# A change to a kernel

A Trainium2 kernel in Tile. Each change is traced through the code before it is run; then its result is given, and at the end why.

## The inputs

From the reference program:

~~~python
kernel_name = 'mk_gnn_ffn_d4_gnn_r8_af9ec4'
~~~

The reference program's inputs, by name, type and shape:

~~~text
x: float32 [384, 512]
src: int32 [6144]
dst: int32 [6144]
L0_gnn_Wv: float32 [512, 512]
L0_gnn_bv: float32 [512]
L0_gnn_Ww: float32 [1024, 1024]
L0_gnn_bw: float32 [1024]
L0_gnn_Wa: float32 [128, 1]
L0_gnn_ba: float32 [1]
L0_gnn_gamma: float32 [512]
L0_gnn_beta: float32 [512]
L1_gnn_W0: float32 [512, 512]
L1_gnn_b0: float32 [512]
L1_gnn_W1: float32 [512, 512]
L1_gnn_b1: float32 [512]
L1_gnn_W2: float32 [512, 512]
L1_gnn_b2: float32 [512]
L1_gnn_gn_weight: float32 [512]
L1_gnn_gn_bias: float32 [512]
L1_gnn_gn_mean_scale: float32 [512]
L1_ffn_w_up: float32 [256, 512]
L1_ffn_w_down: float32 [512, 256]
L2_gnn_W: float32 [512, 512]
L2_gnn_b: float32 [512]
L2_ffn_w_gating: float32 [512, 6]
L2_ffn_gamma: float32 [512]
L2_ffn_w1: float32 [6, 512, 256]
L2_ffn_w2: float32 [6, 256, 512]
L3_gnn_W_self: float32 [512, 512]
L3_gnn_W_neigh: float32 [512, 512]
L3_gnn_bias: float32 [512]
L3_gnn_gamma: float32 [512]
L3_gnn_beta: float32 [512]
L3_ffn_gate_w: float32 [64, 512]
L3_ffn_gate_b: float32 [64]
L3_ffn_w1: float32 [64, 512, 256]
L3_ffn_w3: float32 [64, 512, 256]
L3_ffn_w2: float32 [64, 256, 512]
~~~

## The kernel

This version passes the check below. Parts that the changes do not touch are left out, as marked.

~~~python
from contextlib import ExitStack
import concourse.bass as bass
import concourse.tile as tile
from concourse import mybir
from concourse._compat import with_exitstack
F32 = mybir.dt.float32
BF16 = mybir.dt.bfloat16
I32 = mybir.dt.int32
AF = mybir.ActivationFunctionType
OP = mybir.AluOpType
AX = mybir.AxisListType
P = 128
N = 384
NT = N // P
D = 512
KC = D // P
E = 6144
EC = E // P
H0 = 8
HD0 = D // H0
EW = 2 * D
LN_EPS = 1e-5
# ... lines 23 to 28 stand in the diff
        self.tiles, self.taken = [], 0
    def take(self, n=1):
        first, self.taken = self.taken, self.taken + n
        while len(self.tiles) < min(len(self.loads), first + self.slots):
            self.tiles.append(self.loads[len(self.tiles)]())
        got = self.tiles[first:first + n]
        return got if n > 1 else got[0]
@with_exitstack
def gnn_ffn_kernel(ctx: ExitStack, tc: tile.TileContext, a, out: bass.AP):
    nc = tc.nc
    V, S, G, T = nc.vector, nc.scalar, nc.gpsimd, nc.tensor
    const = ctx.enter_context(tc.tile_pool(name="const", bufs=1))
    wpool = ctx.enter_context(tc.tile_pool(name="weights", bufs=W_BUFS))
    act = ctx.enter_context(tc.tile_pool(name="act", bufs=2))
    rows = ctx.enter_context(tc.tile_pool(name="rows", bufs=3))
    sm = ctx.enter_context(tc.tile_pool(name="small", bufs=3))
    dram = ctx.enter_context(tc.tile_pool(name="dram", bufs=1, space=bass.MemoryType.DRAM))
    ps = ctx.enter_context(tc.tile_pool(name="ps", bufs=3, space=bass.MemoryType.PSUM))
    pt = ctx.enter_context(tc.tile_pool(name="pt", bufs=2, space=bass.MemoryType.PSUM))
    flip = [0]
    def evacuate(dst, src):
        flip[0] ^= 1
        if flip[0]:
            V.tensor_copy(dst, src)
        else:
            S.copy(dst, src)
    x = const.tile([P, NT, D], F32, name="x")
    nc.sync.dma_start(x, a["x"].rearrange("(t p) d -> p t d", p=P))
    srci = const.tile([P, EC], I32, name="srci")
    dsti = const.tile([P, EC], I32, name="dsti")
    nc.scalar.dma_start(srci, a["src"].rearrange("(p c) -> p c", c=EC))
    nc.scalar.dma_start(dsti, a["dst"].rearrange("(p c) -> p c", c=EC))
    def load_kn(src, k, n):
        def load():
            w = wpool.tile([P, 4 * D], F32, name="w8")
            v = w.rearrange("p (k n) -> p k n", k=k)
            nc.sync.dma_start(v, src.rearrange("(k p) n -> p k n", p=P))
            return v
        return load
    def load_pair(src1, src2):
        def load():
            w = wpool.tile([P, 4 * D], F32, name="w8")
            for i, s in enumerate((src1, src2)):
                k = s.shape[0] // P
                nc.sync.dma_start(w[:, i * 2 * D:(i + 1) * 2 * D].rearrange("p (k n) -> p k n", k=k),
# ... lines 74 to 79 stand in the diff
        [load_kn(a["L0_gnn_Wv"], KC, D)]
        + [load_kn(a["L0_gnn_Ww"][i * 2 * P:(i + 1) * 2 * P, :], 2, EW) for i in range(4)]
        + [load_kn(a[f"L1_gnn_W{i}"], KC, D) for i in range(3)]
        + [load_pair(a["L1_ffn_w_upT"], a["L1_ffn_w_downT"])]
# ... lines 84 to 90 stand in the diff
        r = (pool or rows).tile([P, n], F32, name="row" if pool is None else "row_" + name)
        nc.scalar.dma_start(r, bass.AP(tensor=v.tensor, offset=v.offset, ap=[[0, P], [1, n]]))
        return r
    jp = const.tile([P, P], I32, name="jp")
    G.iota(jp, pattern=[[1, P]], base=0, channel_multiplier=-1)
    ident = const.tile([P, P], F32, name="ident")
    V.tensor_scalar(ident, jp, 0.0, None, op0=OP.is_equal)
    identb = const.tile([P, P], BF16, name="identb")
    V.tensor_scalar(identb, jp, 0.0, None, op0=OP.is_equal)
    before = const.tile([P, P], F32, name="before")
    V.tensor_scalar(before, jp, 0.0, None, op0=OP.is_lt)
    nodes = const.tile([P, N], F32, name="nodes")
    G.iota(nodes, pattern=[[1, N]], base=0, channel_multiplier=0, allow_small_or_imprecise_dtypes=True)
    spare = const.tile([P, 1], F32, name="spare")
    G.iota(spare, pattern=[[0, 1]], base=N * N, channel_multiplier=1, allow_small_or_imprecise_dtypes=True)
    down16 = const.tile([P, 16], F32, name="down16")
    G.iota(down16, pattern=[[-1, 16]], base=16, channel_multiplier=0, allow_small_or_imprecise_dtypes=True)
    up16 = const.tile([P, 16], F32, name="up16")
    G.iota(up16, pattern=[[1, 16]], base=0, channel_multiplier=0, allow_small_or_imprecise_dtypes=True)
# ... lines 110 to 119 stand in the diff
        S.activation(dst, src, AF.Sqrt, bias=bias, scale=scale)
        V.reciprocal(dst, dst)
    def layernorm(src, dst=None):
        if dst is None:
            dst = act.tile([P, NT, D], F32, name="xn")
        st = sm.tile([P, NT, 6], F32, name="st")
        mv = sm.tile([P, NT, 2], F32, name="mv")
        for t in range(NT):
            V.bn_stats(st[:, t, :], src[:, t, :])
            V.bn_aggr(mv[:, t, :], st[:, t, :])
        rs = sm.tile([P, NT], F32, name="rs")
        rsqrt(rs, mv[:, :, 1], bias=eps)
        for t in range(NT):
            V.tensor_scalar(dst[:, t, :], src[:, t, :], mv[:, t, 0:1], rs[:, t:t + 1],
                            op0=OP.subtract, op1=OP.mult)
        return dst
    def transposed(src, kc=KC, dt=F32, pool=act):
        xT = pool.tile([P, kc, N], dt, name="xT")
        for k in range(kc):
            p = pt.tile([P, N], dt, name="tp")
            for t in range(NT):
                T.transpose(p[:, t * P:(t + 1) * P], src[:, t, k * P:(k + 1) * P],
                            ident if dt == F32 else identb)
            evacuate(xT[:, k, :], p)
        return xT
    def project(p, xT, t, w, kc=KC, start=True, stop=True):
        for k in range(kc):
            T.matmul(p, lhsT=xT[:, k, t * P:(t + 1) * P], rhs=w(k), start=start and k == 0,
                     stop=stop and k == kc - 1)
    def bc(v, shape, axis):
        return v.unsqueeze(axis).to_broadcast(shape)
    xn = layernorm(x)
    xT = transposed(xn)
    res = xn
    graph = ctx.enter_context(tc.tile_pool(name="graph", bufs=1))
# ... lines 155 to 159 left out
    qd = dram.tile([N, EW], F32, name="qd")
    mat = dram.tile([N * N + P, H0], F32, name="mat")
    attention = ExitStack()
    att = attention.enter_context(tc.tile_pool(name="att", bufs=1))
    vals = att.tile([P, NT, D], F32, name="vals")
    with ExitStack() as s1:
        ep = s1.enter_context(tc.tile_pool(name="edge", bufs=3))
        one = s1.enter_context(tc.tile_pool(name="one", bufs=1))
        fill = one.tile([P, 1152], F32, name="fill")
        G.memset(fill, NEG)
        reps = N * N * H0 // (P * 1152)
        nc.scalar.dma_start(
            mat[:N * N, :].rearrange("(p r f) h -> p r (f h)", p=P, r=reps),
            bc(fill, [P, reps, 1152], 1))
        srcf = one.tile([P, EC], F32, name="srcf")
        dstf = one.tile([P, EC], F32, name="dstf")
        V.tensor_copy(srcf, srci)
        V.tensor_copy(dstf, dsti)
        V.scalar_tensor_tensor(key, srcf, float(N), dstf, op0=OP.mult, op1=OP.add)
        wv, *ww = stream.take(5)
        bw = row("L0_gnn_bw", EW, one)
        for part, dst in ((0, pd), (1, qd)):
            for t in range(NT):
                sb = ep.tile([P, EW], F32, name="gp")
                for h in range(2):
                    p = ps.tile([P, D], F32, name="mm")
                    project(p, xT, t, lambda k: ww[2 * part + k // 2][:, k % 2, h * D:(h + 1) * D])
                    if part == 0:
                        evacuate(sb[:, h * D:(h + 1) * D], p)
                    else:
                        V.tensor_add(sb[:, h * D:(h + 1) * D], p, bw[:, h * D:(h + 1) * D])
                nc.scalar.dma_start(dst[t * P:(t + 1) * P, :], sb)
        dup = one.tile([P, EC], F32, name="dup")
        for c in range(0, EC, 4):
            p = pt.tile([P, 4, P], F32, name="tp")
# ... lines 195 to 201 stand in the diff
        V.tensor_scalar(dup, dup, 1.0, None, op0=OP.min)
        away = one.tile([P, EC], F32, name="away")
        V.tensor_scalar(away, key, -1.0, spare, op0=OP.mult, op1=OP.add)
        V.tensor_mul(away, away, dup)
        V.tensor_add(kidx, key, away)
        wa = row("L0_gnn_Wa", 2 * HD0, one)
        ba = row("L0_gnn_ba", 1, one)
        bv = row("L0_gnn_bv")
        for t in range(NT):
            p = ps.tile([P, D], F32, name="mm")
            project(p, xT, t, lambda k: wv[:, k, :])
            V.tensor_add(vals[:, t, :], p, bv)
        with tc.tile_pool(name="pa", bufs=1, space=bass.MemoryType.PSUM) as pa:
            pc = [pa.tile([P, N], F32, name=f"pc{t}") for t in range(NT)]
            pdeg = ps.tile([P, N], F32, name="mm")
            for c in range(EC):
                gp = ep.tile([P, EW], F32, name="gp")
                gq = ep.tile([P, EW], F32, name="gq")
                G.indirect_dma_start(out=gp, out_offset=None, in_=pd,
                                     in_offset=bass.IndirectOffsetOnAxis(ap=srci[:, c:c + 1], axis=0))
                G.indirect_dma_start(out=gq, out_offset=None, in_=qd,
                                     in_offset=bass.IndirectOffsetOnAxis(ap=dsti[:, c:c + 1], axis=0))
                os_ = ep.tile([P, N], BF16, name="os")
                od = ep.tile([P, N], BF16, name="od")
                V.tensor_scalar(os_, nodes, srcf[:, c:c + 1], None, op0=OP.is_equal)
                V.tensor_scalar(od, nodes, dstf[:, c:c + 1], None, op0=OP.is_equal)
                for t in range(NT):
                    T.matmul(pc[t], lhsT=os_[:, t * P:(t + 1) * P], rhs=od, start=c == 0, stop=c == EC - 1)
                T.matmul(pdeg, lhsT=onesb, rhs=od, start=c == 0, stop=c == EC - 1)
                V.tensor_add(gp, gp, gq)
                V.scalar_tensor_tensor(gp, gp, 0.01, gp, op0=OP.mult, op1=OP.max)
                g3 = gp.rearrange("p (h k) -> p h k", h=H0)
                V.tensor_mul(g3, g3, bc(wa, [P, H0, 2 * HD0], 1))
                w8 = ep.tile([P, H0], F32, name="w8")
                V.tensor_reduce(w8, g3, AX.X, OP.add)
# ... lines 237 to 242 left out
    ps2 = ctx.enter_context(tc.tile_pool(name="ps2", bufs=3, space=bass.MemoryType.PSUM))
    with ExitStack() as s2:
        mp = s2.enter_context(tc.tile_pool(name="mp", bufs=2))
        y = act.tile([P, NT, D], F32, name="y", bufs=1)
        for t in range(NT):
            m = mp.tile([P, N, H0], F32, name="m")
            nc.scalar.dma_start(m, mat[t * P * N:(t + 1) * P * N, :].rearrange("(p j) h -> p j h", j=N))
            mx = sm.tile([P, H0], F32, name="mx")
            V.tensor_reduce(mx, m.rearrange("p j h -> p h j"), AX.X, OP.max)
            V.tensor_scalar(mx, mx, NEG / 10, -1.0, op0=OP.max, op1=OP.mult)
            ex = mp.tile([P, H0, N], F32, name="ex")
            den = sm.tile([P, H0], F32, name="den")
            for h in range(H0):
                S.activation(ex[:, h, :], m[:, :, h], AF.Exp, bias=mx[:, h:h + 1], accum_out=den[:, h:h + 1])
            V.tensor_scalar(den, den, 1e-30, None, op0=OP.max)
            V.reciprocal(den, den)
            py = ps2.tile([P, D], F32, name="acc")
            for h in range(H0):
                p = pt.tile([P, NT, P], F32, name="tp")
                for j in range(NT):
                    T.transpose(p[:, j, :], ex[:, h, j * P:(j + 1) * P], ident)
                et = mp.tile([P, NT, P], F32, name="et", bufs=3)
                evacuate(et, p)
                for j in range(NT):
                    T.matmul(py[:, h * HD0:(h + 1) * HD0], lhsT=et[:, j, :],
                             rhs=vals[:, j, h * HD0:(h + 1) * HD0], start=j == 0, stop=j == NT - 1)
            V.tensor_mul(y[:, t, :].rearrange("p (h d) -> p h d", h=H0),
                         py.rearrange("p (h d) -> p h d", h=H0), bc(den, [P, H0, HD0], 2))
        lo = att.tile([P, NT, D], F32, name="lo")
        V.tensor_scalar(lo, y, 0.0, None, op0=OP.min)
        S.activation(lo, lo, AF.Exp)
        V.scalar_tensor_tensor(y, y, 0.0, res, op0=OP.max, op1=OP.add)
        V.scalar_tensor_tensor(y, lo, -1.0, y, op0=OP.add, op1=OP.add)
        layernorm(y, lo)
        gamma, beta = row("L0_gnn_gamma"), row("L0_gnn_beta")
        V.tensor_mul(lo, lo, bc(gamma, [P, NT, D], 1))
# ... lines 279 to 284 stand in the diff
    for t in range(NT):
        V.tensor_mul(hot[:, t], hot[:, t], bc(down16, [P, 3, 16], 1))
    top = sm.tile([P, NT, 3], F32, name="top")
    V.tensor_reduce(top, hot, AX.X, OP.max)
    some = sm.tile([P, NT, 3], F32, name="some")
    V.tensor_scalar(some, top, 0.5, None, op0=OP.is_gt)
    V.tensor_scalar(top, top, -1.0, 16.0, op0=OP.mult, op1=OP.add)
    V.tensor_mul(top, top, some)
    ival = sm.tile([P, NT], I32, name="ival")
    V.scalar_tensor_tensor(ival, top[:, :, 1], 16.0, top[:, :, 0], op0=OP.mult, op1=OP.add)
    isa = sm.tile([P, NT], I32, name="isa")
    V.tensor_copy(isa, top[:, :, 2])
    sh = sm.tile([P, NT, 2], I32, name="sh")
    V.tensor_tensor(sh[:, :, 0], ival, isa, op=OP.logical_shift_left)
    V.tensor_scalar(sh[:, :, 0], sh[:, :, 0], 255, None, op0=OP.bitwise_and)
    V.tensor_tensor(sh[:, :, 1], ival, isa, op=OP.logical_shift_right)
    ops = sm.tile([P, NT, 2], F32, name="ops")
    V.tensor_scalar(ops, xn[:, :, 39:41], 0.5, None, op0=OP.is_gt)
    left = sm.tile([P, NT], F32, name="left")
    V.tensor_mul(left, ops[:, :, 0], ops[:, :, 1])
    V.tensor_sub(ops[:, :, 1], ops[:, :, 1], left)
    V.tensor_scalar(left, xn[:, :, 0], 0.5, None, op0=OP.is_gt)
    V.tensor_mul(ops, ops, bc(left, [P, NT, 2], 2))
    shf = sm.tile([P, NT, 2], F32, name="shf")
    V.tensor_copy(shf, sh)
    V.tensor_mul(shf, shf, ops)
    ires = sm.tile([P, NT], I32, name="ires")
    V.tensor_add(ires, shf[:, :, 0], shf[:, :, 1])
    inib = sm.tile([P, NT, 2], I32, name="inib")
    V.tensor_scalar(inib[:, :, 0], ires, 15, None, op0=OP.bitwise_and)
    V.tensor_scalar(inib[:, :, 1], ires, 4, None, op0=OP.logical_shift_right)
    nib = sm.tile([P, NT, 2], F32, name="nib")
    V.tensor_copy(nib, inib)
    V.tensor_add(left, ops[:, :, 0], ops[:, :, 1])
    V.tensor_scalar(left, left, 2.0, None, op0=OP.mult)
# ... lines 320 to 327 left out
    V.tensor_scalar(dinv, din, 1.0, None, op0=OP.add)
    rsqrt(dinv, dinv)
    dcol = graph.tile([P, NT], F32, name="dcol")
    for t in range(NT):
        p = pt.tile([P, P], F32, name="tp")
        T.transpose(p, dinv[:, t * P:(t + 1) * P], ident)
        V.tensor_copy(dcol[:, t:t + 1], p[:, 0:1])
    A1 = graph.tile([P, NT, N], F32, name="A1")
    SN = graph.tile([P, NT, N], F32, name="SN")
    for t in range(NT):
        V.tensor_copy(A1[:, t, :], AT[:, t, :])
        V.tensor_add(A1[:, t, t * P:(t + 1) * P], A1[:, t, t * P:(t + 1) * P], ident)
        V.scalar_tensor_tensor(SN[:, t, :], A1[:, t, :], dcol[:, t:t + 1], dinv, op0=OP.mult, op1=OP.mult)
    dis = graph.tile([P, NT], F32, name="dis")
    V.tensor_reduce(dis, A1, AX.X, OP.add)
    rsqrt(dis, dis)
    rdeg = graph.tile([P, N], F32, name="rdeg")
    V.tensor_scalar(rdeg, din, 1.0, None, op0=OP.max)
# ... lines 346 to 348 left out
    xn = layernorm(x)
    hT = transposed(xn)
    cols = const.tile([P, 6, KC], F32, name="cols")
    nc.scalar.dma_start(cols, a["L1_gnn_cols"])
    for i in range(3):
        w = stream.take()
        xw = act.tile([P, NT, D], F32, name="y", bufs=1)
        for t in range(NT):
            p = ps.tile([P, D], F32, name="mm")
            project(p, hT, t, lambda k: w[:, k, :])
            evacuate(xw[:, t, :], p)
        hT = act.tile([P, KC, N], F32, name="xT")
        mean = sm.tile([P, KC], F32, name="mean")
        var = sm.tile([P, KC], F32, name="var")
        for f in range(KC):
            p = ps2.tile([P, N], F32, name="acc")
            for s in range(NT):
                T.matmul(p, lhsT=xw[:, s, f * P:(f + 1) * P], rhs=SN[:, s, :], start=s == 0, stop=s == NT - 1)
            S.activation(hT[:, f, :], p, AF.Relu, bias=cols[:, i, f:f + 1], accum_out=mean[:, f:f + 1])
# ... lines 368 to 374 stand in the diff
        for f in range(KC):
            V.tensor_scalar(hT[:, f, :], hT[:, f, :], var[:, f:f + 1], cols[:, 4, f:f + 1],
                            op0=OP.mult, op1=OP.add)
    for t in range(NT):
        p = pt.tile([P, D], F32, name="tp")
        for f in range(KC):
            T.transpose(p[:, f * P:(f + 1) * P], hT[:, f, t * P:(t + 1) * P], ident)
        V.tensor_add(x[:, t, :], x[:, t, :], p)
    quant = ExitStack()
    qp = quant.enter_context(tc.tile_pool(name="quant", bufs=1))
    def round_(dst, src, scale, low, high):
        r = qp.tile(list(src.shape), F32, name="rnd")
        V.tensor_scalar(r, src, scale, high, op0=OP.mult, op1=OP.min)
        V.tensor_scalar(r, r, low, MAGIC, op0=OP.max, op1=OP.add)
        V.tensor_scalar(dst, r, MAGIC, None, op0=OP.subtract)
    w = stream.take()
    wscale = sm.tile([P, 2], F32, name="wscale")
    for i in range(2):
        V.tensor_reduce(wscale[:, i:i + 1], w[:, i * 2 * D:(i + 1) * 2 * D], AX.X, OP.add,
                        apply_absolute_value=True)
    p = ps.tile([P, 2], F32, name="mm")
    T.matmul(p, lhsT=ones, rhs=wscale, start=True, stop=True)
    V.tensor_scalar(wscale, p, 1.0 / (2 * D * P), 1e-5, op0=OP.mult, op1=OP.max)
    winv = sm.tile([P, 2], F32, name="winv")
# ... lines 399 to 402 left out
    upq = wq[:, :2 * D].rearrange("p (k n) -> p k n", k=KC)
    downq = wq[:, 2 * D:].rearrange("p (k n) -> p k n", k=2)
    F1 = 2 * P
    def quantized(src, n, i):
        big = sm.tile([P, NT], F32, name="big")
        V.tensor_reduce(big, src, AX.X, OP.max, apply_absolute_value=True)
        V.tensor_scalar(big, big, 1e-5, None, op0=OP.max)
        scale = sm.tile([P, NT], F32, name="scale")
        V.reciprocal(scale, big)
        V.tensor_scalar(scale, scale, 127.0, None, op0=OP.mult)
        q = qp.tile([P, NT, n], BF16, name="q")
        for t in range(NT):
            round_(q[:, t, :], src[:, t, :], scale[:, t:t + 1], -128.0, 127.0)
        V.tensor_scalar(big, big, wscale[:, i:i + 1], 1.0 / 127.0, op0=OP.mult, op1=OP.mult)
        return q, big
    xn = layernorm(x)
    q, scale = quantized(xn, D, 0)
    qT = transposed(q, KC, BF16, qp)
    h1 = qp.tile([P, NT, F1], F32, name="h1")
    for t in range(NT):
        p = ps.tile([P, F1], F32, name="mm")
        project(p, qT, t, lambda k: upq[:, k, :])
        V.tensor_scalar(h1[:, t, :], p, scale[:, t:t + 1], 0.0, op0=OP.mult, op1=OP.max)
# ... lines 426 to 428 left out
    for t in range(NT):
        p = ps.tile([P, D], F32, name="mm")
        project(p, qT, t, lambda k: downq[:, k, :], kc=2)
        V.scalar_tensor_tensor(x[:, t, :], p, scale[:, t:t + 1], x[:, t, :], op0=OP.mult, op1=OP.add)
    quant.close()
    xn = layernorm(x)
    xT = transposed(xn)
    w = stream.take()
    b = row("L2_gnn_b")
    g = act.tile([P, NT, D], F32, name="y", bufs=1)
    for t in range(NT):
        p = ps.tile([P, D], F32, name="mm")
        project(p, xT, t, lambda k: w[:, k, :])
        V.tensor_add(g[:, t, :], p, b)
        V.tensor_scalar(g[:, t, :], g[:, t, :], dis[:, t:t + 1], None, op0=OP.mult)
    for t in range(NT):
# ... lines 445 to 458 stand in the diff
                for k in range(KC):
                    T.matmul(p, lhsT=gate[:, k, c], rhs=xT[:, k, :], start=k == 0, stop=k == KC - 1)
                S.activation(hid[:, m, :], p, func)
                if value is not None:
                    p = ps.tile([P, N], F32, name="mm")
                    for k in range(KC):
                        T.matmul(p, lhsT=value[:, k, c], rhs=xT[:, k, :], start=k == 0, stop=k == KC - 1)
                    V.tensor_mul(hid[:, m, :], hid[:, m, :], p)
            return hid, w2
        def output(e, hid, w2):
            for t in range(NT):
                p = ps2.tile([P, D], F32, name="acc")
# ... lines 471 to 483 stand in the diff
    nc.scalar.dma_start(wg, a["L2_ffn_w_gating"].rearrange("(k p) e -> p k e", p=P))
    pr = sm.tile([P, NT, E2], F32, name="pr")
    for t in range(NT):
        p = ps.tile([P, E2], F32, name="mm")
        project(p, xT, t, lambda k: wg[:, k, :])
        V.tensor_copy(pr[:, t, :], p)
    g1 = sm.tile([P, NT], F32, name="g1")
    g2 = sm.tile([P, NT], F32, name="g2")
    sh6 = [P, NT, E2]
    V.tensor_reduce(g1, pr, AX.X, OP.max)
    V.tensor_sub(pr, pr, bc(g1, sh6, 2))
    S.activation(pr, pr, AF.Exp)
    V.tensor_reduce(g1, pr, AX.X, OP.add)
    V.reciprocal(g1, g1)
    V.tensor_mul(pr, pr, bc(g1, sh6, 2))
    V.tensor_reduce(g1, pr, AX.X, OP.max)
    comb = const.tile(sh6, F32, name="comb")
    V.tensor_tensor(comb, pr, bc(g1, sh6, 2), op=OP.is_equal)
    V.tensor_mul(comb, comb, bc(down16[:, :E2], sh6, 1))
    V.tensor_reduce(g2, comb, AX.X, OP.max)
    V.tensor_tensor(comb, comb, bc(g2, sh6, 2), op=OP.is_equal)
    rest = sm.tile(sh6, F32, name="rest")
    V.tensor_mul(rest, pr, comb)
    V.tensor_sub(rest, pr, rest)
    V.tensor_reduce(g2, rest, AX.X, OP.max)
    V.scalar_tensor_tensor(g2, g1, 1e-9, g2, op0=OP.add, op1=OP.add)
    V.reciprocal(g2, g2)
    V.tensor_mul(g1, g1, g2)
    V.tensor_mul(comb, comb, bc(g1, sh6, 2))
    xn = layernorm(xn)
    gamma = row("L2_ffn_gamma")
    V.tensor_mul(xn, xn, bc(gamma, [P, NT, D], 1))
    xT = transposed(xn)
    def load_l2():
        w = stream.take()
        return (w[:, :2 * D].rearrange("p (k n) -> p k n", k=KC), None,
                w[:, 2 * D:].rearrange("p (k n) -> p k n", k=2))
    experts(xT, load_l2, E2, AF.Gelu, lambda t, e: comb[:, t, e:e + 1])
    xn = layernorm(x)
    xT = transposed(xn)
    ws, wn = stream.take(2)
    hn = act.tile([P, NT, D], F32, name="y", bufs=1)
    for t in range(NT):
# ... lines 527 to 533 stand in the diff
        project(p, xT, t, lambda k: ws[:, k, :], stop=False)
        for s in range(NT):
            T.matmul(p, lhsT=AT[:, s, t * P:(t + 1) * P], rhs=hn[:, s, :], start=False, stop=s == NT - 1)
        V.tensor_add(h[:, t, :], p, b)
    layernorm(h, hn)
    gamma, beta = row("L3_gnn_gamma"), row("L3_gnn_beta")
    V.tensor_mul(hn, hn, bc(gamma, [P, NT, D], 1))
    V.tensor_add(hn, hn, bc(beta, [P, NT, D], 1))
# ... lines 542 to 547 stand in the diff
    NG = 8
    GE = E3 // NG
    score = moe.tile([P, NT, E3], F32, name="score", bufs=1)
    pick = moe.tile([P, NT, E3], F32, name="pick", bufs=1)
    for t in range(NT):
        p = ps.tile([P, E3], F32, name="mm")
        project(p, xT, t, lambda k: gw[:, k, :])
        S.activation(score[:, t, :], p, AF.Sigmoid)
        V.tensor_add(pick[:, t, :], score[:, t, :], gb)
    best = sm.tile([P, NT, NG, 8], F32, name="best", bufs=1)
    for t in range(NT):
        for g in range(NG):
            V.max(best[:, t, g, :], pick[:, t, g * GE:(g + 1) * GE])
    gs = sm.tile([P, NT, NG], F32, name="gs")
    V.tensor_add(gs, best[:, :, :, 0], best[:, :, :, 1])
    for t in range(NT):
        sh8 = [P, NG, NG]
        gt = sm.tile(sh8, F32, name="gt")
        eq = sm.tile(sh8, F32, name="eq")
        V.tensor_tensor(gt, bc(gs[:, t, :], sh8, 1), bc(gs[:, t, :], sh8, 2), op=OP.is_gt)
        V.tensor_tensor(eq, bc(gs[:, t, :], sh8, 1), bc(gs[:, t, :], sh8, 2), op=OP.is_equal)
        V.tensor_mul(eq, eq, first8)
        V.tensor_add(gt, gt, eq)
        rank = sm.tile([P, NG], F32, name="rank")
        V.tensor_reduce(rank, gt, AX.X, OP.add)
        V.tensor_scalar(rank, rank, 3.5, None, op0=OP.is_lt)
        pk = pick[:, t, :].rearrange("p (g e) -> p g e", g=NG)
        V.tensor_mul(pk, pk, bc(rank, [P, NG, GE], 2))
        V.tensor_scalar(rank, rank, 1.0, -NEG, op0=OP.subtract, op1=OP.mult)
        V.tensor_add(pk, pk, bc(rank, [P, NG, GE], 2))
        v8 = sm.tile([P, 8], F32, name="v8")
        V.max(v8, pick[:, t, :])
# ... lines 580 to 604 stand in the diff
    d = {k: np.asarray(v) for k, v in inputs.items()}
    for name in ("L1_ffn_w_up", "L1_ffn_w_down", "L2_gnn_W", "L3_gnn_W_self", "L3_gnn_W_neigh", "L3_ffn_gate_w"):
        d[name + "T"] = d.pop(name).T
    d["L0_gnn_Wa"] = d["L0_gnn_Wa"].reshape(-1)
    cols = [d.pop("L1_gnn_" + n) for n in ("b0", "b1", "b2", "gn_weight", "gn_bias", "gn_mean_scale")]
    d["L1_gnn_cols"] = np.stack([c.reshape(KC, P).T for c in cols], axis=1)
    return {k: np.ascontiguousarray(v) for k, v in d.items()}
def kernel(**inputs):
    import concourse.bacc as _bacc
    from concourse.bass_utils import run_bass_kernel_spmd as _run
    nc = _bacc.Bacc("TRN2", target_bir_lowering=False, num_devices=1)
    arrays, args = {}, {}
    for name, v in _laid_out(inputs).items():
        arrays[f"in_{name}_dram"] = v
# ... lines 619 to 624 left out
~~~

## The check

Each version is built for the chip and then run in the instruction-level simulator with its race detector on. The run must end, and the outputs must be finite and agree with the reference within bounds. A version can fail by a data race, a semaphore race, a deadlock, NaN or inf, wrong values, a read of memory that it has not written, or a refusal by the build. The simulator fills memory that was never written with NaN and refuses most reads of bytes that still belong to an earlier tile. Tile gives a tile its slot at its first write; tiles of one tag take their slots in the order in which the code first writes them, while other ready work may be reordered; a deadlock over slots is found when the kernel is built. The race detector takes semaphore waits and drains, with what follows from them, as order. Queue order serves between TensorE's matmuls and transposes, except in the row-tile case below; on another engine it does not order a compute instruction's write after an earlier compute instruction's read, whatever the distance. It also counts as data races, when nothing orders them, two engines on one PSUM bank and 32-partition quadrant, reads included; two matmuls from different row tiles of one tiling mode into one bank and quadrant; and two Pool instructions in which different Q7 cores both read or both write the same 16 partitions, the cores being counted from each operand's start partition. A wait on an engine's compute instruction covers its earlier compute instructions. Most reads of SBUF or PSUM bytes last written under another tensor's name are refused, padding included.

## Change 1, to the kernel above

~~~diff
--- before.py
+++ after.py
@@ -23,6 +23,20 @@
 MAGIC = 12582912.0
 NEG = -1.0e30
 W_BUFS = 7
+STATIC = 7
+SINGLES = 14
+HALF = P // 2
+FAR = 1.0e6
+AHEAD = 4
+BLOCKS = [(r,) for r in range(STATIC)]
+_twos = [(r, r + 1) for r in range(SINGLES, 64, 2)]
+for _r in range(STATIC, SINGLES):
+    BLOCKS += _twos[:3] + [(_r,)]
+    _twos = _twos[3:]
+BLOCKS += _twos
+GROUPS = [[(r,) for r in range(STATIC)], [(r,) for r in range(STATIC, SINGLES)]]
+_twos = [(r, r + 1) for r in range(SINGLES, 64, 2)]
+GROUPS += [_twos[i:i + 5] for i in range(0, len(_twos), 5)]
 class WeightStream:
     def __init__(self, loads, slots):
         self.loads, self.slots = loads, slots
@@ -74,6 +88,24 @@
                                   s.rearrange("(k p) n -> p k n", p=P))
             return w
         return load
+    late, order = [], []
+    RANKED = "a rank has one expert: the permutation's numbers are those of the experts"
+    issued = []
+    def expert_of(order, r):
+        return nc.values_load(order[0:1, r:r + 1], engines=[mybir.EngineType.SP], min_val=0, max_val=E3 - 1,
+                              skip_runtime_bounds_check_because=RANKED)
+    def load_expert(r):
+        def load():
+            with tc.issue_after(issued[-1].ins) if issued else ExitStack():
+                e = r if r < STATIC else expert_of(order[0], r)
+                w = wpool.tile([P, 2, KC, 2 * P], F32, name="w8")
+                for i, n in enumerate(("L3_ffn_w1", "L3_ffn_w3")):
+                    nc.sync.dma_start(w[:, i], a[n][bass.ds(e, 1)].rearrange("o (p k) n -> p (o k) n", p=P))
+                w2 = late[0].tile([P, 2, D], F32, name="w4")
+                last = nc.sync.dma_start(w2, a["L3_ffn_w2"][bass.ds(e, 1)].rearrange("o (p k) n -> p (o k) n", p=P))
+            issued.append(last)
+            return w, w2
+        return load
     E2 = a["L2_ffn_w1"].shape[0]
     E3 = a["L3_ffn_w1"].shape[0]
     stream = WeightStream(
@@ -84,7 +116,7 @@
         + [load_kn(a["L2_gnn_WT"], KC, D)]
         + [load_pair(a["L2_ffn_w1"][e], a["L2_ffn_w2"][e]) for e in range(E2)]
         + [load_kn(a["L3_gnn_W_selfT"], KC, D), load_kn(a["L3_gnn_W_neighT"], KC, D)]
-        + [load_pair(a["L3_ffn_w1"][e], a["L3_ffn_w3"][e]) for e in range(E3)],
+        + [load_expert(r) for b in BLOCKS for r in b],
         W_BUFS)
     def row(name, n=D, pool=None):
         v = a[name]
@@ -110,10 +142,24 @@
     first8 = const.tile([P, 8, 8], F32, name="first8")
     G.iota(first8, pattern=[[-1, 8], [1, 8]], base=0, channel_multiplier=0, allow_small_or_imprecise_dtypes=True)
     V.tensor_scalar(first8, first8, 0.0, None, op0=OP.is_lt)
+    trib = const.tile([P, P], BF16, name="trib")
+    V.tensor_scalar(trib, jp, 0.0, None, op0=OP.is_gt)
+    slots = const.tile([P, P], F32, name="slots")
+    G.iota(slots, pattern=[[1, P]], base=1, channel_multiplier=0, allow_small_or_imprecise_dtypes=True)
+    lane = const.tile([P, 1], F32, name="lane")
+    G.iota(lane, pattern=[[0, 1]], base=1, channel_multiplier=1, allow_small_or_imprecise_dtypes=True)
     onesb = const.tile([P, P], BF16, name="onesb")
     V.memset(onesb, 1.0)
     ones = const.tile([P, P], F32, name="ones")
     V.memset(ones, 1.0)
+    first_row = const.tile([64, 64], F32, name="first_row")
+    V.tensor_scalar(first_row, nodes[:64, :64], -1.0, float(STATIC), op0=OP.mult, op1=OP.add)
+    V.tensor_scalar(first_row, first_row, 0.0, 1000.0, op0=OP.max, op1=OP.mult)
+    first_col = const.tile([64, 1], F32, name="first_col")
+    V.tensor_scalar(first_col, lane[:64, :], -1.0, float(STATIC + 1), op0=OP.mult, op1=OP.add)
+    V.tensor_scalar(first_col, first_col, 0.0, 1000.0, op0=OP.max, op1=OP.mult)
+    eid = const.tile([64, 1], F32, name="eid")
+    V.tensor_scalar(eid, lane[:64, :], -1.0, None, op0=OP.add)
     eps = const.tile([P, 1], F32, name="eps")
     V.memset(eps, LN_EPS)
     def rsqrt(dst, src, bias=0.0, scale=1.0):
@@ -195,7 +241,7 @@
             for i in range(4):
                 T.transpose(p[:, i, :], key[:, c + i:c + i + 1].to_broadcast([P, P]), ident)
             for i in range(4):
-                j = sm.tile([P, P], F32, name="junk")
+                j = sm.tile([P, P], F32, name="junk", bufs=2)
                 V.scalar_tensor_tensor(j, p[:, i, :], key[:, c + i:c + i + 1], before,
                                        op0=OP.is_equal, op1=OP.mult,
                                        accum_out=dup[:, c + i:c + i + 1])
@@ -279,6 +325,7 @@
         V.tensor_add(lo, lo, bc(beta, [P, NT, D], 1))
         V.tensor_add(x, x, lo)
     attention.close()
+    late.append(ctx.enter_context(tc.tile_pool(name="late", bufs=7)))
     xn = layernorm(x)
     hot = sm.tile([P, NT, 3, 16], F32, name="hot")
     V.tensor_scalar(hot, xn[:, :, 64:112].rearrange("p t (f k) -> p t f k", f=3), 0.5, None, op0=OP.is_gt)
@@ -368,7 +415,7 @@
         V.scalar_tensor_tensor(mean, mean, 1.0 / N, cols[:, 5, :], op0=OP.mult, op1=OP.mult)
         for f in range(KC):
             V.tensor_scalar(hT[:, f, :], hT[:, f, :], mean[:, f:f + 1], None, op0=OP.subtract)
-            j = sm.tile([P, N], F32, name="sq")
+            j = sm.tile([P, N], F32, name="sq", bufs=2)
             S.activation(j, hT[:, f, :], AF.Square, accum_out=var[:, f:f + 1])
         rsqrt(var, var, bias=eps, scale=1.0 / N)
         V.tensor_mul(var, var, cols[:, 3, :])
@@ -445,14 +492,14 @@
         p = ps2.tile([P, D], F32, name="acc")
         for s in range(NT):
             T.matmul(p, lhsT=A1[:, s, t * P:(t + 1) * P], rhs=g[:, s, :], start=s == 0, stop=s == NT - 1)
-        r = sm.tile([P, D], F32, name="r512")
+        r = sm.tile([P, D], F32, name="r512", bufs=2)
         S.activation(r, p, AF.Relu, scale=dis[:, t:t + 1])
         V.tensor_add(x[:, t, :], x[:, t, :], r)
     moe = ctx.enter_context(tc.tile_pool(name="moe", bufs=2))
     def experts(xT, load, count, func, weight):
         def hidden(e):
             gate, value, w2 = load()
-            hid = moe.tile([P, 2, N], F32, name="hid")
+            hid = hp.tile([P, 2, N], F32, name="hid")
             for m in range(2):
                 c = slice(m * P, (m + 1) * P)
                 p = ps.tile([P, N], F32, name="mm")
@@ -471,13 +518,19 @@
                 for m in range(2):
                     T.matmul(p, lhsT=hid[:, m, t * P:(t + 1) * P], rhs=w2[:, m, :], start=m == 0, stop=m == 1)
                 V.scalar_tensor_tensor(x[:, t, :], p, weight(t, e), x[:, t, :], op0=OP.mult, op1=OP.add)
-        waiting = None
-        for e in range(count):
-            h = hidden(e)
-            if waiting is not None:
-                output(e - 1, *waiting)
-            waiting = h
-        output(count - 1, *waiting)
+        with tc.tile_pool(name="hidden", bufs=2) as hp:
+            waiting = None
+            for e in range(count):
+                h = hidden(e)
+                if waiting is not None:
+                    output(e - 1, *waiting)
+                waiting = h
+            output(count - 1, *waiting)
+    rows_of = [moe.tile([P, D], F32, name=f"xg{i}", bufs=1) for i in range(AHEAD)]
+    for r in rows_of:
+        G.memset(r, 0.0)
+    parts = dram.tile([8 * N, D], F32, name="parts")
+    nc.gpsimd.dma_start(parts.rearrange("(p r) d -> p r d", p=P), bc(rows_of[0], [P, 8 * N // P, D], 1))
     xn = layernorm(x)
     xT = transposed(xn)
     wg = const.tile([P, KC, E2], F32, name="wg")
@@ -527,7 +580,7 @@
         p = ps.tile([P, D], F32, name="mm")
         project(p, xT, t, lambda k: wn[:, k, :])
         evacuate(hn[:, t, :], p)
-    h = moe.tile([P, NT, D], F32, name="h", bufs=1)
+    h = act.tile([P, NT, D], F32, name="xn")
     b = row("L3_gnn_bias")
     for t in range(NT):
         p = ps2.tile([P, D], F32, name="acc")
@@ -542,6 +595,8 @@
     V.tensor_add(x, x, hn)
     xn = layernorm(x)
     xT = transposed(xn)
+    xnd = dram.tile([N, D], F32, name="xnd")
+    nc.scalar.dma_start(xnd.rearrange("(t p) d -> p t d", p=P), xn)
     gw = moe.tile([P, KC, E3], F32, name="gw", bufs=1)
     nc.scalar.dma_start(gw, a["L3_ffn_gate_wT"].rearrange("(k p) e -> p k e", p=P))
     gb = row("L3_ffn_gate_b", E3, const)
@@ -580,25 +635,230 @@
         left8 = sm.tile([P, E3], F32, name="left8")
         V.match_replace(left8, v8, pick[:, t, :], 2 * NEG)
         V.tensor_tensor(pick[:, t, :], pick[:, t, :], left8, op=OP.not_equal)
+    pickb = moe.tile([P, NT, E3], BF16, name="pickb", bufs=1)
+    V.tensor_copy(pickb, pick)
+    p = ps.tile([P, NT, E3], F32, name="mm")
+    T.matmul(p, lhsT=trib, rhs=pickb, start=True, stop=False)
+    T.matmul(p[:, 1, :], lhsT=onesb, rhs=pickb[:, 0, :], start=False, stop=False)
+    for s in range(2):
+        T.matmul(p[:, 2, :], lhsT=onesb, rhs=pickb[:, s, :], start=False, stop=s == 1)
+    place0 = moe.tile([P, NT, E3], F32, name="place0", bufs=1)
+    V.scalar_tensor_tensor(place0, p, 1.0, pick, op0=OP.add, op1=OP.mult)
+    prow = ps2.tile([E3, E3], F32, name="acc")
+    for t in range(NT):
+        T.matmul(prow, lhsT=onesb[:, :E3], rhs=pickb[:, t, :], start=t == 0, stop=t == NT - 1)
+    crow = moe.tile([E3, E3], F32, name="crow", bufs=1)
+    V.tensor_add(crow, prow, first_row)
+    pcol = ps2.tile([E3, 1], F32, name="acc")
+    for t in range(NT):
+        T.matmul(pcol, lhsT=pickb[:, t, :], rhs=onesb[:, 0:1], start=t == 0, stop=t == NT - 1)
+    ccol = moe.tile([E3, 1], F32, name="ccol", bufs=1)
+    V.tensor_add(ccol, pcol, first_col)
+    ahead = moe.tile([E3, E3], F32, name="ahead", bufs=1)
+    V.scalar_tensor_tensor(ahead, crow, ccol, before[:E3, :E3], op0=OP.is_equal, op1=OP.mult)
+    rankcol = moe.tile([E3, 1], F32, name="rankcol", bufs=1)
+    V.scalar_tensor_tensor(ahead, crow, ccol, ahead, op0=OP.is_gt, op1=OP.add, accum_out=rankcol)
+    perm = moe.tile([E3, E3], F32, name="perm", bufs=1)
+    V.tensor_scalar(perm, nodes[:E3, :E3], rankcol, None, op0=OP.is_equal)
     V.tensor_mul(pick, pick, score)
     tot = sm.tile([P, NT], F32, name="tot")
     V.tensor_reduce(tot, pick, AX.X, OP.add)
     V.reciprocal(tot, tot)
     for t in range(NT):
         V.tensor_scalar(pick[:, t, :], pick[:, t, :], tot[:, t:t + 1], 2.5, op0=OP.mult, op1=OP.mult)
-    def load_w2(e):
-        def load():
-            w = moe.tile([P, 2, D], F32, name="w4", bufs=3)
-            nc.sync.dma_start(w, a["L3_ffn_w2"][e].rearrange("(k p) n -> p k n", p=P))
-            return w
-        return load
-    stream2 = WeightStream([load_w2(e) for e in range(E3)], 3)
-    def load_l3():
-        w = stream.take()
-        return (w[:, :2 * D].rearrange("p (k n) -> p k n", k=KC),
-                w[:, 2 * D:].rearrange("p (k n) -> p k n", k=KC), stream2.take())
-    experts(xT, load_l3, E3, AF.Silu, lambda t, e: pick[:, t, e:e + 1])
-    nc.sync.dma_start(out.rearrange("(t p) d -> p t d", p=P), x)
+    told = moe.tile([P, NT, E3, 6], BF16, name="told", bufs=1)
+    left = moe.tile([P, NT, E3], F32, name="left", bufs=1)
+    nth = moe.tile([P, NT, E3], F32, name="nth", bufs=1)
+    has = moe.tile([P, NT, E3], F32, name="has", bufs=1)
+    for t in range(NT):
+        V.tensor_copy(told[:, t, :, 0], lane.to_broadcast([P, E3]))
+        V.memset(told[:, t, :, 1], float(t * P))
+    def tell(place, wt, c):
+        V.tensor_scalar(has[:, :, c], place[:, :, c], 0.5, None, op0=OP.is_gt)
+        for t in range(NT):
+            V.tensor_tensor_scan(nth[:, t, c], ones[:, :c.stop - c.start], has[:, t, c],
+                                 nth[:, t, c.start - 1:c.start] if c.start else 0.0, op0=OP.mult, op1=OP.add)
+        V.tensor_copy(told[:, :, c, 2], wt[:, :, c])
+        V.tensor_sub(left[:, :, c], wt[:, :, c], told[:, :, c, 2])
+        V.tensor_copy(told[:, :, c, 3], left[:, :, c])
+        V.tensor_sub(left[:, :, c], left[:, :, c], told[:, :, c, 3])
+        V.tensor_copy(told[:, :, c, 4], left[:, :, c])
+        V.tensor_copy(told[:, :, c, 5], nth[:, :, c])
+    tell(place0, pick, slice(0, STATIC))
+    place = moe.tile([P, NT, E3], F32, name="place", bufs=1)
+    weight = moe.tile([P, NT, E3], F32, name="weight", bufs=1)
+    ordi = moe.tile([1, E3], I32, name="ordi", bufs=1)
+    p = ps2.tile([1, E3], F32, name="acc")
+    T.matmul(p, lhsT=eid, rhs=perm, start=True, stop=True)
+    V.tensor_copy(ordi, p)
+    order.append(ordi)
+    for src, dst in ((place0, place), (pick, weight)):
+        p = pt.tile([E3, N], F32, name="tp")
+        for t in range(NT):
+            T.transpose(p[:, t * P:(t + 1) * P], src[:, t, :], ident)
+        turn = moe.tile([E3, N], F32, name="turn", bufs=2)
+        evacuate(turn, p)
+        p = ps.tile([P, NT, E3], F32, name="mm")
+        for t in range(NT):
+            T.matmul(p[:, t, :], lhsT=turn[:, t * P:(t + 1) * P], rhs=perm, start=True, stop=True)
+        evacuate(dst, p)
+    tell(place, weight, slice(STATIC, E3))
+    limit = moe.tile([P, E3], F32, name="limit", bufs=1)
+    V.memset(limit[:, :SINGLES], float(P))
+    V.memset(limit[:, SINGLES:], float(HALF))
+    hasb = moe.tile([P, NT, E3], BF16, name="pickb", bufs=1)
+    V.tensor_scalar(hasb, place, 0.5, None, op0=OP.is_gt)
+    p = ps2.tile([P, E3], F32, name="acc")
+    for t in range(NT):
+        T.matmul(p, lhsT=onesb, rhs=hasb[:, t, :], start=t == 0, stop=t == NT - 1)
+    most = moe.tile([P, E3], F32, name="most", bufs=1)
+    V.scalar_tensor_tensor(most, p, float(N), limit, op0=OP.add, op1=OP.subtract)
+    many = moe.tile([P, 1], I32, name="many", bufs=1)
+    V.tensor_reduce(many, most, AX.X, OP.max)
+    with ExitStack() as s3:
+        ex = s3.enter_context(tc.tile_pool(name="experts", bufs=2))
+        tables = {}
+        def table(g):
+            blocks = GROUPS[g]
+            n = len(blocks)
+            two = len(blocks[0]) == 2
+            p = ps.tile([P, n, 2, 6], F32, name="mm")
+            for i, b in enumerate(blocks):
+                sel = ex.tile([P, NT, P], BF16, name="sel")
+                if two:
+                    V.tensor_tensor(sel.rearrange("p t (h c) -> p t h c", h=2),
+                                    slots[:, :HALF].unsqueeze(1).unsqueeze(1).to_broadcast([P, NT, 2, HALF]),
+                                    bc(place[:, :, b[0]:b[0] + 2], [P, NT, 2, HALF], 3), op=OP.is_equal)
+                else:
+                    src = place0 if b[0] < STATIC else place
+                    V.tensor_tensor(sel, bc(slots, [P, NT, P], 1), bc(src[:, :, b[0]], [P, NT, P], 2),
+                                    op=OP.is_equal)
+                for t in range(NT):
+                    T.matmul(p[:, i, :len(b), :], lhsT=sel[:, t, :], rhs=told[:, t, b[0]:b[0] + len(b), :],
+                             start=t == 0, stop=t == NT - 1)
+            num = ex.tile([P, n], F32, name="num")
+            wts = ex.tile([P, n], F32, name=f"wts{g}", bufs=1)
+            nthc = ex.tile([P, n], F32, name="nthc")
+            none = ex.tile([P, n], F32, name="none")
+            src = ex.tile([P, n], I32, name=f"src{g}", bufs=1)
+            dst = ex.tile([P, n], I32, name=f"dst{g}", bufs=1)
+            for h in range(2 if two else 1):
+                c = slice(h * HALF, (h + 1) * HALF) if two else slice(0, P)
+                V.tensor_reduce(num[c], p[c, :, h, 0:2], AX.X, OP.add)
+                V.tensor_reduce(wts[c], p[c, :, h, 2:5], AX.X, OP.add)
+                V.tensor_copy(nthc[c], p[c, :, h, 5])
+            V.tensor_scalar(none, num, 0.0, FAR, op0=OP.is_equal, op1=OP.mult)
+            V.scalar_tensor_tensor(src, num, -1.0, none, op0=OP.add, op1=OP.add)
+            V.scalar_tensor_tensor(none, num, 8.0, none, op0=OP.mult, op1=OP.add)
+            V.scalar_tensor_tensor(dst, nthc, -9.0, none, op0=OP.add, op1=OP.add)
+            for i, b in enumerate(blocks):
+                tables[b] = src[:, i:i + 1], dst[:, i:i + 1], wts[:, i:i + 1]
+        def gather(i):
+            b = BLOCKS[i]
+            if b not in tables:
+                table(next(g for g, bs in enumerate(GROUPS) if b in bs))
+            r = rows_of[i % AHEAD]
+            G.indirect_dma_start(out=r, out_offset=None, in_=xnd,
+                                 in_offset=bass.IndirectOffsetOnAxis(ap=tables[b][0], axis=0),
+                                 bounds_check=N - 1, oob_is_err=False)
+        def turned(i):
+            p = pt.tile([P, KC, P], F32, name="tp")
+            r = rows_of[i % AHEAD].rearrange("c (p k) -> c k p", k=KC)
+            for k in range(KC):
+                T.transpose(p[:, k, :], r[:, k, :], ident)
+            xe = ex.tile([P, KC, P], F32, name="xe")
+            evacuate(xe, p)
+            return xe
+        def halves(b):
+            return [slice(0, P)] if len(b) == 1 else [slice(0, HALF), slice(HALF, P)]
+        def hidden(b, xe, ws):
+            p = ps.tile([P, 2, 2 * P], F32, name="mm")
+            for k in range(KC):
+                for c, (w, _) in zip(halves(b), ws):
+                    T.matmul(p[c], lhsT=xe[:, k, c], rhs=w[:, :, k, :], start=k == 0, stop=k == KC - 1)
+            hid = ex.tile([P, 2 * P], F32, name="hide")
+            S.activation(hid, p[:, 0, :], AF.Silu)
+            V.tensor_mul(hid, hid, p[:, 1, :])
+            return hid
+        def turned_hidden(hid):
+            p = pt.tile([P, 2, P], F32, name="tp")
+            v = hid.rearrange("c (p m) -> c m p", m=2)
+            for m in range(2):
+                T.transpose(p[:, m, :], v[:, m, :], ident)
+            hT = ex.tile([P, 2, P], F32, name="hT")
+            evacuate(hT, p)
+            return hT
+        def output(b, hT, ws):
+            _, dst, wts = tables[b]
+            p = ps2.tile([P, D], F32, name="acc")
+            for m in range(2):
+                for c, (_, w2) in zip(halves(b), ws):
+                    T.matmul(p[c], lhsT=hT[:, m, c], rhs=w2[:, m, :], start=m == 0, stop=m == 1)
+            ye = ex.tile([P, D], F32, name="ye", bufs=3)
+            V.tensor_scalar(ye, p, wts, None, op0=OP.mult)
+            G.indirect_dma_start(out=parts, out_offset=bass.IndirectOffsetOnAxis(ap=dst, axis=0),
+                                 in_=ye, in_offset=None, bounds_check=8 * N - 1, oob_is_err=False)
+        for i in range(AHEAD - 1):
+            gather(i)
+        xe = turned(0)
+        waiting = None
+        for i, b in enumerate(BLOCKS):
+            ws = stream.take(len(b))
+            ws = ws if len(b) == 2 else [ws]
+            hid = hidden(b, xe, ws)
+            if i + AHEAD - 1 < len(BLOCKS):
+                gather(i + AHEAD - 1)
+            if i + 1 < len(BLOCKS):
+                xe = turned(i + 1)
+            if waiting is not None:
+                output(*waiting)
+            waiting = b, turned_hidden(hid), ws
+        output(*waiting)
+    count = nc.values_load(many[0:1, 0:1], min_val=0, max_val=2 * N)
+    with tc.If(count > N), ExitStack() as s4:
+        op_ = s4.enter_context(tc.tile_pool(name="overflow", bufs=2))
+        far = op_.tile([P, NT, E3], F32, name="far", bufs=1)
+        V.tensor_tensor(far, place, bc(limit, [P, NT, E3], 1), op=OP.is_gt)
+        V.tensor_mul(far, far, weight)
+        for r in range(E3):
+            w = wpool.tile([P, 4 * D], F32, name="w8")
+            e = expert_of(ordi, r)
+            for i, n in enumerate(("L3_ffn_w1", "L3_ffn_w3")):
+                nc.sync.dma_start(w[:, i * 2 * D:(i + 1) * 2 * D].rearrange("p (k n) -> p k n", k=KC),
+                                  a[n][bass.ds(e, 1)].rearrange("o (k p) n -> p (o k) n", p=P))
+            w2 = late[0].tile([P, 2, D], F32, name="w4")
+            nc.sync.dma_start(w2, a["L3_ffn_w2"][bass.ds(e, 1)].rearrange("o (k p) n -> p (o k) n", p=P))
+            gate = w[:, :2 * D].rearrange("p (k n) -> p k n", k=KC)
+            value = w[:, 2 * D:].rearrange("p (k n) -> p k n", k=KC)
+            hid = op_.tile([P, 2, N], F32, name="ohid")
+            for m in range(2):
+                c = slice(m * P, (m + 1) * P)
+                p = ps.tile([P, N], F32, name="mm")
+                for k in range(KC):
+                    T.matmul(p, lhsT=gate[:, k, c], rhs=xT[:, k, :], start=k == 0, stop=k == KC - 1)
+                S.activation(hid[:, m, :], p, AF.Silu)
+                p = ps.tile([P, N], F32, name="mm")
+                for k in range(KC):
+                    T.matmul(p, lhsT=value[:, k, c], rhs=xT[:, k, :], start=k == 0, stop=k == KC - 1)
+                V.tensor_mul(hid[:, m, :], hid[:, m, :], p)
+            for t in range(NT):
+                p = ps2.tile([P, D], F32, name="acc")
+                for m in range(2):
+                    T.matmul(p, lhsT=hid[:, m, t * P:(t + 1) * P], rhs=w2[:, m, :], start=m == 0, stop=m == 1)
+                V.scalar_tensor_tensor(x[:, t, :], p, far[:, t, r:r + 1], x[:, t, :], op0=OP.mult, op1=OP.add)
+    view = parts.rearrange("(t p j) d -> t p j d", t=NT, p=P)
+    for t in range(NT):
+        lo, hi = (wpool.tile([P, 4, D], F32, name="w8") for _ in range(2))
+        nc.sync.dma_start(lo, view[t, :, 0:4, :])
+        nc.sync.dma_start(hi, view[t, :, 4:8, :])
+        p = ps.tile([P, D], F32, name="mm")
+        for j in range(4):
+            T.matmul(p, lhsT=ident, rhs=hi[:, j, :], start=j == 0, stop=j == 3)
+        V.tensor_add(lo[:, 0:2, :], lo[:, 0:2, :], lo[:, 2:4, :])
+        V.tensor_add(lo[:, 0, :], lo[:, 0, :], lo[:, 1, :])
+        V.tensor_add(x[:, t, :], x[:, t, :], lo[:, 0, :])
+        V.tensor_add(x[:, t, :], x[:, t, :], p)
+        nc.scalar.dma_start(out[t * P:(t + 1) * P, :], x[:, t, :])
 _OUT = (N, D)
 def _laid_out(inputs):
     import numpy as np
~~~

### Trace

1. The diff in order.
 - Constants: `BLOCKS`, `GROUPS`, `STATIC`, `SINGLES`.
 - `load_expert`: "w8" plus new "w4" tiles, with a runtime expert index on SP.
 - Stream list: experts now in `BLOCKS` order.
 - Constants `trib`, `slots`, `lane`, `first_row`, `first_col`, `eid`.
 - `junk`, `sq`, `r512` drop to two buffers.
 - `late` pool: 7 "w4" slots.
 - `hid` moves to a pool `hidden`.
 - `rows_of` zeroed; DRAM `parts` zeroed from it.
 - `h` takes tag "xn"; DRAM `xnd` written.
 - Routing: `place0`, `perm`, `told`, `tell`, `ordi`, `place`, `weight`, `many`.
 - Block loop: gather, transpose, hidden, output, scatter.
 - `tc.If(count > N)` overflow; final sum and store.

2. Block lists. Ranks 14..63 give 25 pairs. `BLOCKS` is 7 singles, then seven times three pairs and one single (21 pairs), then 4 pairs: 7+28+4 = 39 blocks, 64 ranks. `GROUPS` holds 7, 7 and five times 5 pairs. Every block lies in one group.

3. Is `order[0]` or `late[0]` read before it exists? With F the stream index of rank 0, a take at `first` loads up to first+7. The take of `ws, wn` at F-2 loads ranks 0..4. Block 0 loads ranks 0..6, all below `STATIC`. Block 1 loads rank 7, and `order.append(ordi)` is traced before it. F is 12+E2, so no expert load comes until first exceeds 5+E2, long after `late.append`. Closed.

4. Slot deadlock? At block i the take loads tile first+6, whose "w4" slot belongs to tile first-1, read by `output` of block i-1, traced after the take. That output needs `turned_hidden` and older weights. Tiles of block i were loaded earlier: the previous take reached at least first+5, and a pair needs first and first+1. `issue_after` chains SP loads only behind SP loads, in slot order. Scatters run on the Pool queue and do not wait for SP. No cycle. The "w8" of tile first-1 is freed by an already traced `hidden`.

5. Ranks. `before` is j<p. `crow[e,e']` is the count of e' plus 1000·(7−e') for e'<7; `lane` is p+1, so `first_col` is 1000·(7−p) likewise. Counts come from bf16 ones and 0/1 with fp32 sums, exact. `rankcol` adds greater counts and equal earlier ones, a permutation with 0..6 fixed. `perm[e,r]` is one-hot; `eid` times `perm` gives the expert of each rank, within 0..63.

6. Places. `trib` is 1 for j>p, so `lhsT=trib` counts earlier tokens in the tile. The first matmul covers p[:, 0:3, :] with start; the next add tile sums to columns 1 and 2 with start=False where bits are set. Multiplying (count+1) by `pick` gives place 1.. or 0. The turned versions transpose [128,64] blocks into [64,384] (1536 bytes, one bank) and multiply by `perm`; each t writes disjoint columns as a finished group, so a later `first_mm` breaks no open sum.

7. `tell`. First call: scan over columns 0..6 from 0.0; second: columns 7..63 with initial `nth[:, t, 6:7]`, written by the first. `told` columns: lane 1..128, t·128 up to 256, three bf16 pieces of the weight, nth up to 8; all exact enough. All six are written before any `table` of that group. Are reads of `has` or `left` ahead of writes? Each call writes its slice first.

8. `table`. Group 0: `p` is 7·2·6 fp32, 336 bytes. Singles write only h=0 and read only h=0. Pairs write both columns on 128 rows; rows 0..63 read h=0, rows 64..127 read h=1, matching `sel`'s (h c). The pair compare has three free dims, which fits the three 3-D patterns the Trainium skill gives for that layout. For token 130, num is 131: src 130; with nth 3, dst is 131·8+3−9 = 1042 = 130·8+2. Empty slots: num 0, src 999999, dst 999991, weight 0; both exceed the bounds checks and are skipped.

9. Stale rows: gather skips out-of-range rows. Is memory unwritten there? `rows_of` is memset whole, under the same names, and later leftovers are finite; weight 0 and a skipped scatter discard them. Gather i+3 reuses the buffer of block i−1, whose transposes are traced earlier, so the tracked order covers it. The fill of `parts` writes 128·24 = 3072 rows from row buffer 0 and is tracked against the later gather.

10. Layouts. `w1` is loaded "(p k) n", so partition p, index k is feature 4p+k; `turned` uses "c (p k) -> c k p", the same. `w2` has feature 2p+m and `turned_hidden` uses the same split. `hidden` output is 2·256 fp32 = 2 KiB, one bank, N=512. For pairs the halves write partitions 0..63 and 64..127, interleaved by k with `start` on each half. The Trainium skill's PSUM page makes the zero region bank times written quadrants, so the halves' bits are independent; it also permits different column tiles in one bank. Both use rows 0..127, so no row-tile clash. SiLU and the multiply read one bank on two engines, which Tile serialises.

11. Scatters. Is `parts` written twice? Rows tok·8+nth−1 are unique per token and expert. Writes and the final `view` reads share one DRAM tile, so dependencies are tracked. `xnd` likewise is stored before its gathers.

12. Overflow. `many` is count+384−limit, at most 704, within 768; the If runs above 384, meaning some rank beyond 128 or 64 rows. `far` covers exactly those places. `xT` has no later tile of its tag. Register loads in that loop lack `issue_after`; how many can be live depends on the builder, not decidable from these lines.

13. Final loop: `lo` and `hi` are 2048 fp32 "w8" tiles; rows 4..7 are summed by TensorE, 0..3 by VectorE, then added to `x` and stored. PSUM stays 3+2+3 banks. The `h` tag change keeps [P, NT, D] and is written before reading.

14. SBUF: `late` adds 28 KiB, the block pool about 16, the moe tiles about 20, against the removed "w4", `h` and `hid`. Parts of the pools are left out, so the total cannot be formed; it looks tight but not shown over.

15. No fault follows. The riskiest new access is the partial gather into `rows_of`, closed by `G.memset(r, 0.0)` and the zero weights. Remaining doubts are space and registers. The forecast is a pass.

Verdict before the run: it passes the check (chance of passing: 77 in 100).

### Result

The version passed the check. It also gave the right result on a Trainium2 chip.

## Why change 1 passed

A near version deadlocked:

~~~text
DeadlockException: Deadlock detected!
Tile wts_3981 (needed by I-3987, InstTensorReduce from kernel.py::742) is waiting for a slot of tag 'wts' (without tag= or offset=, a tile's tag is its name) of pool 'experts' (bufs=2); all of that tag's slots are held by wts_3553, wts_3747.
Tile sel_4438 (needed by I-4439, InstTensorTensor from kernel.py::723) is waiting for a slot of tag 'sel' (without tag= or offset=, a tile's tag is its name) of pool 'experts' (bufs=2); all of that tag's slots are held by sel_4428, sel_4433.
[cut]
~~~

From that version to this one (the hunks that bear on the fault; 2 others are left out):

~~~diff
--- before.py
+++ after.py
@@ -732,9 +738,9 @@
                              start=t == 0, stop=t == NT - 1)
             num = ex.tile([P, n], F32, name="num")
-            wts = ex.tile([P, n], F32, name="wts")
+            wts = ex.tile([P, n], F32, name=f"wts{g}", bufs=1)
             nthc = ex.tile([P, n], F32, name="nthc")
             none = ex.tile([P, n], F32, name="none")
-            src = ex.tile([P, n], I32, name="src")
-            dst = ex.tile([P, n], I32, name="dst")
+            src = ex.tile([P, n], I32, name=f"src{g}", bufs=1)
+            dst = ex.tile([P, n], I32, name=f"dst{g}", bufs=1)
             for h in range(2 if two else 1):
                 c = slice(h * HALF, (h + 1) * HALF) if two else slice(0, P)
~~~

The place most easily broken is the lifetime of the block tables. `table(g)` runs when a gather first needs its group, three blocks ahead, and `output` reads `dst` and `wts` later.

By the code, group 0 serves blocks 0 to 6, group 2 (the first five pairs) blocks 7, 8, 9, 11, 12, and group 1 blocks 10 to 34 at intervals. `gather(10)` calls `table(1)` in trip 7, before the `output` of block 6 is traced and with group 2 in use: three groups live at once. At `gather(13)` groups 1, 2 and 3 are live.

The near version gave `wts`, `src` and `dst` one tag each with two slots. Its message matches: `wts_3981` waits, both slots held by `wts_3553` and `wts_3747`. The passing version writes `name=f"wts{g}", bufs=1`, likewise for `src` and `dst`: one slot per group, so no `wts`, `src` or `dst` waits for another group's readers.

The deciding rule, from the language and the message: tiles of one tag share `bufs` slots, and when all of that tag's slots are held, the next tile waits for one. At `gather(10)` group 0's slot can still be freed, since `output` of block 6 needs nothing from `table(1)`. At `gather(13)` group 2's cannot: its last reader, `output` of block 12, needs `turned_hidden` of block 12, whose "tp" tile is first written after that of `turned(13)`, and `turned(13)` needs `gather(13)` and so `table(3)`. The message does not say which groups its three names stand for, so that they are these is only likely. Two other hunks of that repair are not printed; no run separates them from the renaming. The deadlock was found while building, so that version reached no chip.

The trace in hindsight. Step 15 decided the pass, but by the zeroed rows; no step counted live `wts`, `src` and `dst` tables. Step 4, the slot step, closed on weights alone.

False in step 4: "the previous take reached at least first+5". After a pair the previous take began at first-2 and reached first+4; the block's tiles, first and first+1, are still covered.

Also false in step 4: "do not wait for SP". The scatter sends `ye`, computed from `w2`, which `nc.sync.dma_start` fills.

False in step 3: "Block 1 loads rank 7". The stream follows `BLOCKS`, so the eighth expert load is rank 14, from the first pair; its index is read from `order[0]` too, which is appended earlier, so the conclusion stands.

The result settles the space left open in step 14 and, for the build, the registers of step 12. Whether the run's data entered the overflow branch is not shown. Step 14 rested partly on left-out pools.

To carry over. Where tables are built lazily by group and blocks of several groups interleave, count the groups live from first gather to last output, and compare that with the `bufs` of every tag held that long.
